# A change to a kernel

A Trainium2 kernel in Tile. Each change is traced through the code before it is run; then its result is given, and at the end why.

## The reference

~~~python
import numpy as np
import jax
import jax.numpy as jnp
def _softmax(x, axis=-1):
    return jax.nn.softmax(x, axis=axis)
def _gelu(x):
    return jax.nn.gelu(x, approximate=True)
def _silu(x):
    return jax.nn.silu(x)
def _sigmoid(x):
    return jax.nn.sigmoid(x)
def _layernorm(x, axis=-1, eps=1e-05):
    m = jnp.mean(x, axis=axis, keepdims=True)
    v = jnp.var(x, axis=axis, keepdims=True)
    return (x - m) / jnp.sqrt(v + eps)
def _scatter_add(tgt, idx, src, axis=0):
    return tgt.at[idx].add(src)
def _segment_sum(src, seg, n):
    return jax.ops.segment_sum(src, seg, n)
kernel_name = 'mk_recurrent_d1_jaxref_r8_1856e0'
def setup_inputs(seed: int=0):
    np.random.seed(seed)
    _w = jnp.asarray
    def _L0_attn_setup():
        import math
        import jax, jax.numpy as jnp
        import numpy as np
        N_HEADS = 32
        ALIBI_BIAS_MAX = 8
        def _alibi_slopes(n_heads, alibi_bias_max=8):
            _n = 2 ** math.ceil(math.log2(n_heads))
            m = jnp.arange(1, _n + 1, dtype=jnp.float32) * (alibi_bias_max / _n)
            slopes = 1.0 / jnp.power(2.0, m)
            if _n != n_heads:
                slopes = jnp.concatenate([slopes[1::2], slopes[::2]])[:n_heads]
            return slopes
        key = jax.random.key(seed)
        k1, k2, k3 = jax.random.split(key, 3)
        B, S, D = (1, 256, 512)
        x = jax.random.normal(k1, (B, S, D), dtype=jnp.float32)
        w_qkv = jax.random.normal(k2, (3 * D, D), dtype=jnp.float32) * 0.02
        b_qkv = jnp.zeros((3 * D,), dtype=jnp.float32)
        w_out = jax.random.normal(k3, (D, D), dtype=jnp.float32) * 0.02
        b_out = jnp.zeros((D,), dtype=jnp.float32)
        return {'x': x, 'w_qkv': w_qkv, 'b_qkv': b_qkv, 'w_out': w_out, 'b_out': b_out}
    _L0_attn_in = _L0_attn_setup()
    def _L0_ffn_setup():
        import jax, jax.numpy as jnp
        import numpy as np
        _TRIPLES = [(1, 2, 3), (1, 4, 5), (1, 7, 6), (2, 4, 6), (2, 5, 7), (3, 4, 7), (3, 6, 5)]
        def _oct_struct():
            S = np.zeros((8, 8, 8), np.float32)
            S[0, 0, 0] = 1.0
            for i in range(1, 8):
                S[0, i, i] = 1.0
                S[i, 0, i] = 1.0
                S[i, i, 0] = -1.0
            for a, b, c in _TRIPLES:
                for x, y, z in ((a, b, c), (b, c, a), (c, a, b)):
                    S[x, y, z] = 1.0
                    S[y, x, z] = -1.0
            return jnp.asarray(S)
        S_OCT = _oct_struct()
        N_EMBD = 512
        HIDDEN = 1366
        def ternary_dequant(W):
            scale = jnp.mean(jnp.abs(W))
            Wq = scale * jnp.clip(jnp.round(W / scale), -1.0, 1.0)
            return W + jax.lax.stop_gradient(Wq - W)
        def oct_ternary_linear(xp, W):
            Wq = ternary_dequant(W)
            M = jnp.einsum('jik,jod->koid', S_OCT, Wq)
            return jnp.einsum('...id,koid->...ko', xp, M)
        key = jax.random.key(seed)
        k1, k2, k3, k4 = jax.random.split(key, 4)
        B, T = (2, 256)
        d8, h8 = (N_EMBD // 8, HIDDEN // 8)
        std_in = 1.0 / np.sqrt(N_EMBD)
        std_h = 1.0 / np.sqrt(HIDDEN)
        return {'x': jax.random.normal(k1, (B, T, N_EMBD), jnp.float32), 'w_gate': jax.random.normal(k2, (8, h8, d8), jnp.float32) * std_in, 'w_up': jax.random.normal(k3, (8, h8, d8), jnp.float32) * std_in, 'w_down': jax.random.normal(k4, (8, d8, h8), jnp.float32) * std_h}
    _L0_ffn_in = _L0_ffn_setup()
    _d = {'L0_attn_x': _L0_attn_in['x'], 'L0_attn_w_qkv': _L0_attn_in['w_qkv'], 'L0_attn_b_qkv': _L0_attn_in['b_qkv'], 'L0_attn_w_out': _L0_attn_in['w_out'], 'L0_attn_b_out': _L0_attn_in['b_out'], 'L0_ffn_w_gate': _L0_ffn_in['w_gate'], 'L0_ffn_w_up': _L0_ffn_in['w_up'], 'L0_ffn_w_down': _L0_ffn_in['w_down']}
    _x0 = _d['L0_attn_x']
    _d['L0_attn_x'] = jax.random.normal(jax.random.fold_in(jax.random.key(seed), 1), (2, 1024, 512), dtype=_x0.dtype)
    del _x0
    return _d
def reference(L0_attn_x, L0_attn_w_qkv, L0_attn_b_qkv, L0_attn_w_out, L0_attn_b_out, L0_ffn_w_gate, L0_ffn_w_up, L0_ffn_w_down):
    def _L0_attn_ref(x, w_qkv, b_qkv, w_out, b_out):
        import math
        import jax, jax.numpy as jnp
        import numpy as np
        N_HEADS = 32
        ALIBI_BIAS_MAX = 8
        def _alibi_slopes(n_heads, alibi_bias_max=8):
            _n = 2 ** math.ceil(math.log2(n_heads))
            m = jnp.arange(1, _n + 1, dtype=jnp.float32) * (alibi_bias_max / _n)
            slopes = 1.0 / jnp.power(2.0, m)
            if _n != n_heads:
                slopes = jnp.concatenate([slopes[1::2], slopes[::2]])[:n_heads]
            return slopes
        B, S, D = x.shape
        H = N_HEADS
        hd = D // H
        qkv = jnp.einsum('bsd,od->bso', x, w_qkv) + b_qkv
        q, k, v = jnp.split(qkv, 3, axis=-1)
        q = q.reshape(B, S, H, hd)
        k = k.reshape(B, S, H, hd)
        v = v.reshape(B, S, H, hd)
        scale = 1.0 / math.sqrt(hd)
        scores = jnp.einsum('bqhd,bkhd->bhqk', q, k) * scale
        slopes = _alibi_slopes(H, ALIBI_BIAS_MAX)
        positions = jnp.arange(1 - S, 1, dtype=jnp.float32)
        alibi = slopes[:, None] * positions[None, :]
        scores = scores + alibi[None, :, None, :]
        causal = jnp.arange(S)[:, None] >= jnp.arange(S)[None, :]
        scores = jnp.where(causal[None, None, :, :], scores, jnp.float32(-1000000000.0))
        attn = jax.nn.softmax(scores, axis=-1)
        out = jnp.einsum('bhqk,bkhd->bqhd', attn, v).reshape(B, S, D)
        return jnp.einsum('bsd,od->bso', out, w_out) + b_out
    def _L0_ffn_ref(x, w_gate, w_up, w_down):
        import jax, jax.numpy as jnp
        import numpy as np
        _TRIPLES = [(1, 2, 3), (1, 4, 5), (1, 7, 6), (2, 4, 6), (2, 5, 7), (3, 4, 7), (3, 6, 5)]
        def _oct_struct():
            S = np.zeros((8, 8, 8), np.float32)
            S[0, 0, 0] = 1.0
            for i in range(1, 8):
                S[0, i, i] = 1.0
                S[i, 0, i] = 1.0
                S[i, i, 0] = -1.0
            for a, b, c in _TRIPLES:
                for x, y, z in ((a, b, c), (b, c, a), (c, a, b)):
                    S[x, y, z] = 1.0
                    S[y, x, z] = -1.0
            return jnp.asarray(S)
        S_OCT = _oct_struct()
        N_EMBD = 512
        HIDDEN = 1366
        def ternary_dequant(W):
            scale = jnp.mean(jnp.abs(W))
            Wq = scale * jnp.clip(jnp.round(W / scale), -1.0, 1.0)
            return W + jax.lax.stop_gradient(Wq - W)
        def oct_ternary_linear(xp, W):
            Wq = ternary_dequant(W)
            M = jnp.einsum('jik,jod->koid', S_OCT, Wq)
            return jnp.einsum('...id,koid->...ko', xp, M)
        B, T, D = x.shape
        xp = x.reshape(B, T, 8, D // 8)
        gate = oct_ternary_linear(xp, w_gate).reshape(B, T, -1)
        up = oct_ternary_linear(xp, w_up).reshape(B, T, -1)
        h = jax.nn.silu(gate) * up
        hp = h.reshape(B, T, 8, h.shape[-1] // 8)
        out = oct_ternary_linear(hp, w_down).reshape(B, T, D)
        return out
    x = L0_attn_x
    xn = _layernorm(x, axis=-1)
    s = _L0_attn_ref(xn, L0_attn_w_qkv, L0_attn_b_qkv, L0_attn_w_out, L0_attn_b_out)
    g = _silu(_L0_ffn_ref(xn, L0_ffn_w_gate, L0_ffn_w_up, L0_ffn_w_down))
    x = x + s * g
    return x
_drawn_inputs = setup_inputs
def setup_inputs(seed=0):
    import zlib
    import numpy as np
    out = dict(_drawn_inputs(seed))
    spreads = {'L0_attn_b_qkv': (0.0, 0.8), 'L0_attn_b_out': (0.0, 0.8)}
    factors = {'L0_attn_w_qkv': 8.0,
     'L0_attn_w_out': 8.0,
     'L0_ffn_w_gate': 5.778,
     'L0_ffn_w_up': 5.581,
     'L0_ffn_w_down': 5.571}
    for name, (base, spread) in spreads.items():
        noise = np.random.default_rng([zlib.crc32(name.encode()), seed]).standard_normal(out[name].shape)
        drawn = base * np.exp(spread * noise) if base else spread * noise
        out[name] = jnp.asarray(drawn.astype(out[name].dtype))
    for name, factor in factors.items():
        out[name] = (out[name] * factor).astype(out[name].dtype)
    return out
~~~

## The kernel

This version passes the check below. Parts that the changes do not touch are left out, as marked.

~~~python
from contextlib import ExitStack
import numpy as np
import concourse.bass as bass
import concourse.tile as tile
from concourse import mybir
from concourse.masks import make_identity
from concourse._compat import with_exitstack
F32 = mybir.dt.float32
F32R = mybir.dt.float32r
BF16 = mybir.dt.bfloat16
AF = mybir.ActivationFunctionType
ALU = mybir.AluOpType
AX = mybir.AxisListType
PSUM = bass.MemoryType.PSUM
DRAM = bass.MemoryType.DRAM
P = 128
B, S, D = 2, 1024, 512
NT = B * S
H, HD = 32, 16
NG = H // 4
KD = D // P
C8, H8 = D // 8, 170
HID = 8 * H8
NM = (HID + P - 1) // P
EPS = 1e-5
BIG = 1e30
ROW_M, ROW_A = 16, 17
NR = 128
_TRIPLES = [(1, 2, 3), (1, 4, 5), (1, 7, 6), (2, 4, 6), (2, 5, 7), (3, 4, 7), (3, 6, 5)]
# ... lines 30 to 45 left out
TERMS = octonion_terms()
class InOrder:
    def __init__(self, tc, engine, held):
        self._tc, self._engine, self._held = tc, engine, held
    def __getattr__(self, name):
        issue = getattr(self._engine, name)
        def held(*args, **kwargs):
            ins = issue(*args, **kwargs)
            return self._tc.keep_in_program_order(ins) if self._held else ins
        return held
# ... lines 56 to 74 left out
):
    nc = tc.nc
    held = [True]
    act_, dve_, pool_, sp_ = (
        InOrder(tc, engine, held) for engine in (nc.scalar, nc.vector, nc.gpsimd, nc.sync)
    )
    def pe(ins):
        return tc.keep_in_program_order(ins)
    NP = NG // 2
    VC = HD + 1
    TT = NT // P
    const = ctx.enter_context(tc.tile_pool(name="const", bufs=1))
    dram = ctx.enter_context(tc.tile_pool(name="dram", bufs=1, space=DRAM))
    spill = ctx.enter_context(tc.tile_pool(name="spill", bufs=2, space=DRAM))
    aw = ctx.enter_context(tc.tile_pool(name="aw", bufs=1))
    wqp = ctx.enter_context(tc.tile_pool(name="wqp", bufs=1))
    stg = ctx.enter_context(tc.tile_pool(name="stg", bufs=2))
    vp = ctx.enter_context(tc.tile_pool(name="vp", bufs=2))
    pp = ctx.enter_context(tc.tile_pool(name="pp", bufs=3))
    op = ctx.enter_context(tc.tile_pool(name="op", bufs=2))
    wk = ctx.enter_context(tc.tile_pool(name="wk", bufs=2))
    ps_e = ctx.enter_context(tc.tile_pool(name="ps_e", bufs=3, space=PSUM))
    ps_x = ctx.enter_context(tc.tile_pool(name="ps_x", bufs=2, space=PSUM))
    ps_o = ctx.enter_context(tc.tile_pool(name="ps_o", bufs=1, space=PSUM))
    ps_m = ctx.enter_context(tc.tile_pool(name="ps_m", bufs=2, space=PSUM))
    ident = const.tile([P, P], F32, name="ident")
    make_identity(nc, ident)
    eps = const.tile([P, 1], F32, name="eps")
    dve_.memset(eps, EPS)
    ones = const.tile([64, P], F32, name="ones")
    dve_.memset(ones, 1.0)
    xnT = const.tile([P, KD, NT], F32, name="xnT")
    att = dram.tile([TT, P, D], F32, name="att")
    proj = dram.tile([TT, P, D], F32, name="proj")
    al_dram = dram.tile([2, H, S], F32, name="al_dram")
    signs_dram = dram.tile([2, 64, HID], F32, name="signs_dram")
    mw = dram.tile([NM, P, 4, P], F32, name="mw")
    wq_raw, wq_tiles = {}, {}
    def load_wq(gp, eng):
        t = wqp.tile([P, 2, KD, 2, 4, 32], F32, tag="wqr", name=f"wqr_{gp[0]}_{gp[1]}")
        for n in range(2):
            eng.dma_start(
                out=t[:, n].rearrange("p k w h e -> p (k w h e)"), in_=wqk[2 * gp[1] + n]
            )
        wq_raw[gp] = t
    def compact_wq(gp):
        t = wq_raw.pop(gp)
        w = wqp.tile([P, KD, 2, P], F32, tag="wq", name=f"wq_{gp[0]}_{gp[1]}")
        for n in range(2):
            for k in range(KD):
                pool_.tensor_copy(
                    w[:, k, :, n * 64 : (n + 1) * 64].rearrange("p w (h d) -> p w h d", d=HD),
                    t[:, n, k, :, :, 0:HD],
                )
        wq_tiles[gp] = w
    q_ring, k_ring = [], []
    def add_ring(pool, qs, ks):
        for n in range(qs):
            q = pool.tile([P, 4, 512], F32R, name=f"q_stack{len(q_ring)}")
            pool_.memset(q[64:128].bitcast(F32), 0.0)
            pool_.memset(q[64:66].bitcast(F32), 1.0)
            q_ring.append(q)
        for n in range(ks):
            k = pool.tile([P, 4, 512], F32R, name=f"k_stack{len(k_ring)}")
            eng = dve_ if len(k_ring) < 2 else pool_
            eng.memset(k[64:128].bitcast(F32), -1.0)
            k_ring.append(k)
    wv_tiles = {}
    def load_wv(n):
        w = wqp.tile([P, KD, D // 2], F32, tag="wv", name=f"wv_{n}")
        sp_.dma_start(
            out=w,
            in_=wv.rearrange("(k p) n -> p k n", p=P)[:, :, n % 2 * 256 : n % 2 * 256 + 256],
        )
        wv_tiles[n] = w
    bqk_sb = aw.tile([P, 2, NP], F32, name="bqk_sb")
    bv_sb = aw.tile([P, D], F32, name="bv_sb")
    mask = aw.tile([P, 512], F32, name="mask")
    bo_sb = aw.tile([P, D], F32, name="bo_sb")
    scale = {n: aw.tile([P, 3], F32, name=f"sc_{n}") for n in "gud"}
    early = ctx.enter_context(tc.tile_pool(name="early", bufs=1))
    wop = ctx.enter_context(tc.tile_pool(name="wop", bufs=1))
    wo_sb = []
    x_tiles = {}
    def load_x(t, eng):
        tag = ("ot", "ot", "oT", "oT", "y", "y", "posb", "scr")[t if t < 8 else 2 + t % 4]
        xt = wk.tile([P, D], F32, tag=tag, name=f"xt_{t}", bufs=1 if t in (6, 7) else 2)
        eng.dma_start(out=xt, in_=x[t * P : (t + 1) * P, :])
        x_tiles[t] = xt
    warm = wk.tile([64, 1], F32, tag="rs1", name="warm")
# ... lines 165 to 177 left out
    al_sb = stg.tile([P, S], F32, tag="st", name="al_sb")[0:H, :]
    pool_.dma_start(out=al_sb, in_=calibi)
    pool_.dma_start(out=mask, in_=cmask)
    pool_.dma_start(out=bv_sb, in_=bv.partition_broadcast(P))
# ... lines 182 to 184 left out
    def measure(t, n):
        if t % n == 0:
            moments[t // n * n] = wk.tile([P, n, 2], F32, tag=f"mv{n}", name=f"mv_{t}")
        mv = moments[t // n * n]
        st = wk.tile([P, 6], F32, tag="lst", name=f"lst_{t}")
        dve_.bn_stats(st, x_tiles[t])
        dve_.bn_aggr(mv[:, t % n, :], st)
    def root(t, n):
        mv = moments[t]
        sd = wk.tile([P, n], F32, tag=f"sd{n}", name=f"sd_{t}")
        act_.activation(sd, mv[:, :, 1], AF.Sqrt, bias=eps)
        rs = wk.tile([P, n], F32, tag=f"rs{n}", name=f"rs_{t}")
        dve_.reciprocal(rs, sd)
        nb = wk.tile([P, n], F32, tag=f"nb{n}", name=f"nb_{t}")
        dve_.scalar_tensor_tensor(nb, mv[:, :, 0], -1.0, rs, ALU.mult, ALU.mult)
        moments[t] = rs, nb
    def normal(t, n):
        rs, nb = moments[t // n * n]
        i = t % n
        xt = x_tiles.pop(t)
        act_.activation(
            xt, xt, AF.Identity, bias=nb[:, i : i + 1], scale=rs[:, i : i + 1]
        )
        xn_tiles[t] = xt
    ident16 = aw.tile([P, P], BF16, name="ident16")
    mask16 = aw.tile([P, 2, P], BF16, name="mask16")
    def make_mask():
        make_identity(nc, ident16)
        pool_.memset(mask16, 0.0)
        pool_.affine_select(
            out=mask16,
            in_=mask16,
            pattern=[[0, 2], [1, P]],
            compare_op=ALU.is_ge,
            fill=-BIG,
            base=0,
            channel_multiplier=-1,
        )
    assert all(j == i ^ k for (i, k), (j, _) in TERMS.items())
    sgn = {n: const.tile([P, 4, 8], F32, name=f"sgn_{n}") for n in "id"}
    def make_signs():
        for n, term in (("i", lambda r, c: TERMS[r, c][1]), ("d", lambda r, c: TERMS[c, r][1])):
            pool_.memset(sgn[n], 1.0)
            for row in range(8):
                for col in range(8):
                    if term(row, col) < 0:
                        lo = (row % 2) * 64
                        pool_.memset(sgn[n][lo : lo + 64, row // 2, col : col + 1], -1.0)
    w_tiles = {}
    def load_weight(src, name, eng):
        home, tag = (pp, "p") if name == "g" else (vp, "v")
        w = home.tile([P, 8, H8], F32, tag=tag, name=f"w_{name}")
        eng.dma_start(out=w[0:64].rearrange("p j o -> p (j o)"), in_=src)
        pairs = src.rearrange("p (j s o) -> p j s o", s=2, o=H8)
        swapped = w[64:128].rearrange("p (j s) o -> p j s o", s=2)
        for n in range(2):
            eng.dma_start(out=swapped[:, :, n, :], in_=pairs[:, :, 1 - n, :])
        w_tiles[name] = w
    def ternary_sum(name):
        w = w_tiles[name][0:64].rearrange("p j o -> p (j o)")
        part = wk.tile([64, 1], F32, tag="wsum", name=f"wsum_{name}")
        dve_.tensor_reduce(part, w, AX.X, ALU.add, apply_absolute_value=True)
        w_tiles[name, "sum"] = part
    def ternary_total(name):
        tot = ps_m.tile([P, 512], F32, tag="m", name=f"tot_{name}")
        part = w_tiles.pop((name, "sum"))
        pe(nc.tensor.matmul(tot[:, 0:1], lhsT=ones, rhs=part, start=True, stop=True))
        sc = scale[name]
        n = 1.0 / (64 * HID)
        dve_.tensor_scalar_mul(sc[:, 0:1], tot[:, 0:1], n)
        dve_.tensor_scalar_mul(sc[:, 1:2], sc[:, 0:1], 0.5)
        dve_.tensor_scalar_mul(sc[:, 2:3], sc[:, 0:1], -0.5)
    def ternary_signs(name):
        w = w_tiles[name].rearrange("p j o -> p (j o)")
        sc = scale[name]
        q = wop.tile([P, HID], F32, tag="wo", name=f"q_{name}")
        dve_.tensor_scalar(q, w, sc[:, 2:3], None, ALU.is_lt)
        dve_.scalar_tensor_tensor(w, w, sc[:, 1:2], q, ALU.is_gt, ALU.subtract)
    def keep_signs(n, name):
        sp_.dma_start(
            out=signs_dram[n], in_=w_tiles[name][0:64].rearrange("p j o -> p (j o)")
        )
    nat = {}
    def expand_down(kp, half):
        if half == 0:
            nat[kp] = wop.tile([P, 8, H8], F32, tag="wo", name=f"m_d_{kp}")
        for k in range(4 * half, 4 * half + 4):
            act_.activation(
                nat[kp][:, k, :],
                w_tiles["d"][:, k ^ kp * 2, :],
                AF.Identity,
                scale=sgn["d"][:, kp, k : k + 1],
            )
    def turn_down(kp, first):
        m = nat[kp].rearrange("p k o -> p (k o)")
        last = min(first + 4, NM)
        pt = ps_m.tile([P, 4, P], F32, tag="m", name=f"ptd_{kp}_{first}")
# ... lines 282 to 284 left out
        md = wk.tile([P, 4, P], F32R, tag="ot", name=f"md_{kp}_{first}")
# ... lines 286 to 295 left out
    def alibi_parts():
        for n in range(2):
            home, tag = (stg, "st") if n else (wop, "wo")
            part = home.tile([P, S], F32R, tag=tag, name=f"al_{n}")[0:H, :]
            if n == 0:
                dve_.tensor_copy(part, al_sb)
                high = part
            else:
                dve_.tensor_tensor(part, al_sb, high.bitcast(F32), ALU.subtract)
            sp_.dma_start(out=al_dram[n], in_=part.bitcast(F32))
    def norm_item(t):
        pt = ps_m.tile([P, KD, P], F32, tag="m", name=f"ptx_{t}")
        xn = xn_tiles.pop(t)
        for c in range(KD):
            pe(nc.tensor.transpose(pt[:, c, :], xn[:, c * P : (c + 1) * P], ident))
        act_.copy(xnT[:, :, t * P : (t + 1) * P], pt)
    def q_of(b, g, half):
        return q_ring[(2 * (b * NG + g) + half) % 4]
    def k_of(b, g, half):
        return k_ring[(2 * (b * NG + g) + half) % 5]
    v_tiles, parts = {}, {}
    def begin_v(b, hh):
        v_tiles[b, hh] = vp.tile([P, 8, 16 * VC + 16], F32, tag="v", name=f"v_{b}_{hh}")
        pool_.memset(v_tiles[b, hh], 1.0)
    def v_items(b, hh):
        box = {}
        def product(kt, c):
            if (b, hh) not in v_tiles:
                begin_v(b, hh)
            if c == 0:
                box[kt] = ps_m.tile([P, 512], F32, tag="m", name=f"pv_{b}_{hh}_{kt}")
# ... lines 327 to 352 left out
    def qk_items(b, gp):
        box = {}
        def product(which, c, kt):
            if (which, c, kt) == (0, 0, 0):
                if (b, gp) not in wq_tiles:
                    compact_wq((b, gp))
                parts[b, gp] = [
                    spill.tile([2, P, S], F32, tag=f"sp{w}", name=f"sp_{b}_{gp}_{w}")
                    for w in range(2)
                ]
            if kt == 0:
                box["ps"] = ps_m.tile([P, 512], F32, tag="m", name=f"pqk_{b}_{gp}_{which}_{c}")
# ... lines 365 to 380 left out
            st = stg.tile([P, 2, 512], F32R, tag="st", name=f"st_{b}_{gp}_{which}_{c}")
# ... lines 382 to 396 left out
        ]
    def heads(t, l, g, first, n):
        lo = (g % 2) * 64
        return t[l, lo : lo + 64, first : first + n].rearrange("(h d) n -> d h n", d=HD)
    def fill_k(b, g, half):
        k = k_of(b, g, half)
        for r in range(4):
            sp_.dma_start(
                out=k[r * HD : (r + 1) * HD].bitcast(F32),
                in_=heads(parts[b, g // 2][1], r % 2, g, half * 512, 512),
            )
        sp_.dma_start(
            out=k[64:66].bitcast(F32),
            in_=al_dram[:, 4 * g : 4 * g + 4, half * 512 : half * 512 + 512],
        )
    def fill_q(b, g, half):
        q = q_of(b, g, half)
        for r in range(4):
            sp_.dma_start(
                out=q[r * HD : (r + 1) * HD].bitcast(F32),
                in_=heads(parts[b, g // 2][0], r // 2, g, half * 512, 512),
            )
    def max_items(b, g, qc):
        tiles = {}
        def begin():
            for name in ("left", "mx")[1 - qc :]:
                tiles[name] = wk.tile([P, 4, 4], F32, tag=name, name=f"{name}_{b}_{g}_{qc}")
        def products(tl, first, count, c, n):
            ps = ps_x.tile([P, 512], F32, tag="x", name=f"s1_{b}_{g}_{4 * qc + tl}_{c}_{first}")
            for j in range(count):
                pe(
                    nc.tensor.matmul(
                        ps[:, j * n : (j + 1) * n],
                        lhsT=q_of(b, g, qc)[0 : NR - 2, first + j, tl * P : (tl + 1) * P],
                        rhs=k_of(b, g, c)[0 : NR - 2, first + j, :n],
                        start=True,
                        stop=True,
                    )
                )
            return ps[:, 0 : count * n].rearrange("p (h n) -> p h n", n=n)
        def left(tl, i):
            if (tl, i) == (0, 0):
                begin()
            ps = products(tl, i, 1, 0, 512)
            dve_.tensor_reduce(tiles["left"][:, tl, i : i + 1], ps, AX.X, ALU.max)
        def diagonal(tl, first, count):
            if (qc, tl, first) == (0, 0, 0):
                begin()
            n = (tl + 1) * P
            ps = products(tl, first, count, qc, n)
            block = ps[:, :, tl * P : n]
            dve_.tensor_tensor(
                block,
                block,
                mask[:, 384:512].rearrange("p (h n) -> p h n", h=1).to_broadcast([P, count, P]),
                ALU.add,
            )
            dve_.tensor_reduce(
                tiles["mx"][:, tl, first : first + count], ps, AX.X, ALU.max
            )
        items = []
        for tl in range(4):
            if qc:
                for i in range(4):
                    items.append((1, 512, False, lambda tl=tl, i=i: left(tl, i)))
            count = (4, 2, 1, 1)[tl]
            for i in range(0, 4, count):
                items.append(
                    (
                        count,
                        (tl + 1) * P,
                        True,
                        lambda tl=tl, i=i, count=count: diagonal(tl, i, count),
                    )
                )
        return items, tiles
    def split_max(b, g, qc, tiles):
        mx = tiles["mx"]
        if qc:
            dve_.tensor_tensor(mx, mx, tiles["left"], ALU.max)
        rm = wk.tile([P, 4, 2, 4], F32, tag="rm", name=f"rm_{b}_{g}_{qc}")
        tiles["rm"] = rm
        dve_.tensor_copy(rm[:, :, 0, :].bitcast(F32R), mx)
        dve_.tensor_tensor(rm[:, :, 1, :], mx, rm[:, :, 0, :], ALU.subtract)
    def place_max(b, g, qc, tiles):
        q = q_of(b, g, qc)
        ps = ps_m.tile([P, 512], F32, tag="m", name=f"pm_{b}_{g}_{qc}")
        for tl in range(4):
            pe(
                nc.tensor.transpose(
                    ps[0:8, tl * P : (tl + 1) * P],
                    tiles["rm"][:, tl].rearrange("p l h -> p (l h)"),
                    ident,
                )
            )
        mr = wk.tile([8, 512], F32R, tag="mr", name=f"mr_{b}_{g}_{qc}", bufs=1)
        act_.copy(mr, ps[0:8, :])
        for n in range(2):
            pool_.dma_start(
                out=q[NR - 2 + n : NR - 1 + n].bitcast(F32),
                in_=mr[4 * n : 4 * n + 4, :].bitcast(F32),
            )
    p_tiles, po_tiles = {}, {}
    def cells_of(qc):
        d = 4 * qc
        return [((kt, 0, 512),) for kt in range(d)] + [
            ((d, 0, 512),),
            ((d + 1, 0, 384), (d + 3, 384, 128)),
            ((d + 2, 0, 256),),
        ]
    def banks_of(qc):
        found = []
        for n, cell in enumerate(cells_of(qc)):
            if cell[0][2] == 256:
                for i in (0, 2):
                    found.append((n, i, [(cell[0][0], i + j, 256 * j, 256) for j in range(2)]))
            else:
                for i in range(4):
                    found.append((n, i, [(kt, i, c0, w) for kt, c0, w in cell]))
        return found
    def exp_step(b, g, qc, n, i, pieces):
        q = q_of(b, g, qc)
        if i == 0:
            p_tiles[b, g, qc, n] = pp.tile(
                [P, 4, 512], F32, tag="p", name=f"p_{b}_{g}_{qc}_{n}"
            )
        ps = ps_e.tile([P, 512], F32, tag="e", name=f"s2_{b}_{g}_{qc}_{n}_{i}")
        for kt, h, c0, w in pieces:
            pe(
                nc.tensor.matmul(
                    ps[:, c0 : c0 + w],
                    lhsT=k_of(b, g, kt // 4)[0:NR, h, kt % 4 * P : (kt % 4 + 1) * P],
                    rhs=q[0:NR, h, 512 - w : 512],
                    start=(c0 == 0),
                    stop=(kt < 4 * qc),
                )
            )
        return ps
    def mask_step(ps, pieces):
        if len(pieces) == 1:
            out, rhs = ps[:, 0:P], mask16[:, 0, :]
        else:
            step = pieces[1][2]
            out = ps.rearrange("p (c n) -> p c n", n=P)[:, 0 :: step // P, :]
            rhs = mask16
        pe(nc.tensor.matmul(out, lhsT=ident16, rhs=rhs, start=False, stop=True))
    def exp_of(b, g, qc, n, i, ps):
        p = p_tiles[b, g, qc, n].rearrange("p h n -> p (h n)")
        c = i * 512 if n < 4 * qc + 2 else i * 256
        act_.activation(p[:, c : c + 512], ps, AF.Exp, scale=0.25)
    def value_step(b, g, qc, n, cell):
        last = 4 * qc + 2
        if n == 0:
            po_tiles[b, g, qc] = ps_o.tile([P, 512], F32, tag="po", name=f"po_{b}_{g}_{qc}")
        po = po_tiles[b, g, qc]
        v = v_tiles[b, g // 4]
        p = p_tiles.pop((b, g, qc, n)).rearrange("p h n -> p (h n)")
        part = 256 if n == last else 512
        for kt, c0, w in cell:
            for i in range(4):
                h = (g % 4) * 4 + i
                pe(
                    nc.tensor.matmul(
                        po[32 * i : 32 * i + 32, 512 - w : 512],
                        lhsT=v[:, kt, h * VC : h * VC + 32],
                        rhs=p[:, i * part + c0 : i * part + c0 + w],
                        start=(n == 0),
                        stop=(n == last),
                    )
                )
        if n == last:
            posb = wk.tile([P, 512], F32, tag="posb", name=f"posb_{b}_{g}_{qc}", bufs=1)
            act_.copy(posb, po)
            po_tiles[b, g, qc] = posb
    def normalise(b, g, qc):
        posb = po_tiles.pop((b, g, qc))
        o = op.tile([P, 4, 64], F32, tag="o", name=f"o_{b}_{g}_{qc}")
        pt = ps_m.tile([P, 4, 4, 32], F32, tag="m", name=f"pt_{b}_{g}_{qc}")
        for tl in range(4):
# ... lines 576 to 582 left out
        rl = wk.tile([P, 4, 4, 1], F32, tag="rl", name=f"rl_{b}_{g}_{qc}")
# ... lines 584 to 594 left out
    def out_items(b, qc):
        turned, fetched, box = {}, {}, {}
        def fetch(t):
            ot = wk.tile([P, D], F32, tag="ot", name=f"ot_{b}_{t}")
            sp_.dma_start(out=ot, in_=att[b * (S // P) + t])
            fetched[t] = ot
        def turn(t):
            ot = fetched.pop(t)
            turned_out[0] += 1
            pt = ps_m.tile([P, 512], F32, tag="m", name=f"pot_{b}_{t}")
# ... lines 605 to 612 left out
            oT = wk.tile([P, KD, P], F32, tag="oT", name=f"oT_{b}_{t}")
            act_.copy(oT.rearrange("p c q -> p (c q)"), pt)
            turned[t] = oT
        def product(t, c):
            n = b * (S // P) + t
            if c == 0:
                box["now"] = ps_m.tile([P, 512], F32, tag="m", name=f"pout_{n}")
# ... lines 620 to 631 left out
            y = wk.tile([P, D], F32, tag="y", name=f"y_{n}")
            dve_.tensor_tensor(y, ps, bo_sb, ALU.add)
            sp_.dma_start(out=proj[n], in_=y)
        def first():
            fetch(4 * qc)
            fetch(4 * qc + 1)
        def go_on(t):
            if t % 4 < 2:
                fetch(t + 2)
            turn(t + 1)
# ... lines 642 to 652 left out
    units = [(b, g, qc) for b in range(B) for g in range(NG) for qc in range(2)]
    units[-2:] = units[:-3:-1]
    NU = len(units)
# ... lines 656 to 658 left out
    for _, _, qc in units:
# ... lines 660 to 669 left out
    side = []
    def add(items, first, last, ok):
        first, last = max(first, -1), max(last, -1)
        lo, hi = (at[u] if u >= 0 else int(u * size[1]) for u in (first, last))
        total = sum(it[0] for it in items)
        done = 0
        for it in items:
            side.append((lo + (hi - lo) * done / total, ok, it))
            done += it[0]
    E, V, M = [0], [0], [0]
# ... lines 680 to 683 left out
    def unit_of(lst, n):
        return lst[n][0] if n < len(lst) else NU
# ... lines 686 to 708 left out
        for n, qc in enumerate((0, 1) if b + 1 < B else (1, 0)):
# ... lines 710 to 720 left out
    def weights_left():
        return "weights" not in known
    def waits_x():
        return any(it[2] == "x" or it[2] and it[2][0] == "n" for it in behind)
# ... lines 725 to 742 left out
    def put(items):
        lead_in.extend((-1, None, it) for it in items)
    def quick(emit):
        lead_in.append((-1, None, (0, emit, "none")))
    def later(emit, model=None, need=None, cost=0, kind="none"):
        behind.append((emit, model, need, cost, kind, int(begin[0] * (size[0] + size[1]) / 2)))
    def set_known(key, t):
        known[key] = t
    def load_later(w, name):
        later(
            lambda: load_weight(w, name, act_),
            lambda: set_known(("l", name), now[0] + 9000),
            ("k", name),
        )
    begin = [0]
    def weight(name):
        later(
            lambda: ternary_sum(name),
            lambda: set_known(("s", name), run_dve(now[0], 1600)),
            ("l", name),
        )
        later(lambda: ternary_total(name), None, ("s", name), 60)
        later(
            lambda: ternary_signs(name),
            lambda: set_known(("w", name), run_dve(now[0] + 200, 3000)),
        )
    def spread(kp, half):
        later(
            lambda: expand_down(kp, half),
            lambda: set_known(
                ("e", kp), run_act(max(now[0], known["w", "d"]), 1300)
            ),
        )
# ... lines 776 to 794 left out
    def load_wo():
        wo_sb.append(wop.tile([P, KD, D], F32, tag="wo", name="wo_sb"))
        pool_.dma_start(out=bo_sb, in_=bo.partition_broadcast(P))
        pool_.dma_start(out=wo_sb[0], in_=wo.rearrange("(k p) n -> p k n", p=P))
    idle = ps_e.tile([P, 512], F32, tag="e", name="idle")
    for n in range(20):
        pe(nc.tensor.matmul(idle[:, 0:P], lhsT=ones, rhs=ones, start=True, stop=True))
    qk, vs = qk_items(0, 0), v_items(0, 0)
    def tokens(t):
        measure(t, 1)
        root(t, 1)
        normal(t, 1)
    def norm_of(t):
        put([(436, lambda: norm_item(t), "t", ("n", t))])
    make_mask()
    compact_wq((0, 0))
    add_ring(early, 1, 0)
    make_signs()
    load_weight(wg, "g", pool_)
    known.update({("n", t): 7500 + 1600 * t for t in range(8)})
    known.update({("l", "g"): 40000})
# ... lines 816 to 857 left out
    later(load_wo)
    side = [(d, ok or (lambda: True), it) for d, ok, it in lead_in + side]
    done_qk = [0]
    SWITCH = {
        ("R", "V"): 95,
        ("F", "V"): 95,
        ("B", "V"): 95,
        ("V", "R"): 200,
        ("V", "F"): 100,
        ("V", "B"): 95,
        ("R", "B"): 60,
        ("F", "B"): 95,
        ("B", "R"): 105,
        ("B", "F"): 50,
    }
    SOON = 80
    RUN = 1800
    HELD = 1e12
    now, kind = [0.0], ["F"]
    act, dve = [0.0], [0.0]
    e_free, x_free, m_free = [0.0] * 3, [0.0] * 2, [0.0] * 2
    o_free = [0.0]
    p_ready, placed, fill_at = {}, {}, []
    link = [0.0]
    turns, norms, masks = [], [], []
    S_ = [0]
    def take(pool):
        pool.sort()
        return pool
    def run_pe(k, ready, cost):
        now[0] = max(ready, now[0] + SWITCH.get((kind[0], k), 0)) + cost
        kind[0] = k
    def run_act(t, cost):
        act[0] = max(act[0], t) + cost
        return act[0]
    def run_dve(t, cost):
        dve[0] = max(dve[0], t) + cost
        return dve[0]
    qk_done = []
    def try_fill():
        n, part = divmod(fills[0], 4)
        if n >= B * NG or len(qk_done) <= (n // 2 + 1 if n > 1 else part // 2):
            return
        if unit_of(exps, E[0]) < 2 * (n - 2) + (0, 1, 2, 2)[part]:
            return
        (fill_q if part % 2 else fill_k)(n // NG, n % NG, part // 2)
        fills[0] += 1
        link[0] = max(now[0], link[0], qk_done[n // 2 + 1 if n > 1 else part // 2]) + 4500
        fill_at.append(link[0] + 2500)
    def try_fetch():
        for n, k in enumerate(fetches):
            if k in fetched or k not in stored or stored[k] > now[0]:
                continue
            if turned_out[0] == 4 * n:
                fetches[k]()
                fetched[k] = now[0] + 6000
    def next_max(pos):
        if M[0] == len(maxs):
            return []
        u, n, count, heads_in, cost, diagonal, emit = maxs[M[0]]
        fill = 4 * (u // 2) + 1 + 2 * units[u][2]
        if fills[0] <= fill or n == 0 and u >= 2 and u - 2 not in placed:
            return []
        def go():
            emit()
            M[0] += 1
            run_pe("R", ready, heads_in * max(cost * 0.417 + 18, 108))
            end = run_dve(
                now[0] + 150,
                heads_in * cost * 1.04 + 70 + (heads_in * 135 + 70) * diagonal,
            )
            take(x_free)[0] = end + 60
            if n == count - 1:
                split_max(*units[u], mtiles[u])
                turns.append((u, run_dve(end, 500) + 100))
        mpos = at[u] + (at[u + 1] - at[u]) * n / count
        lead = size[1] + size[0] * 0.6
        ready = max(fill_at[fill], min(x_free))
        return [(ready, 4 if mpos < pos + lead else 5.5, 0, go)]
    def next_exp():
        if E[0] == len(exps):
            return []
        u, n, i, pieces = exps[E[0]]
        diagonal = n >= 4 * units[u][2]
        if u not in placed or V[0] < cells_at[u] + n - 2:
            return []
        def after(ps):
            exp_of(*units[u], n, i, ps)
            end = run_act(now[0] + 150, 510)
            e_free[e_free.index(HELD)] = end + 60
            if i == (3 if len(pieces) == 1 or pieces[0][3] == 384 else 2):
                p_ready[cells_at[u] + n] = end + 60
        def go():
            ps = exp_step(*units[u], n, i, pieces)
            E[0] += 1
            run_pe("R", ready, sum(max(w * 0.417 + 18, 108) for _, _, _, w in pieces))
            take(e_free)[0] = HELD
            if diagonal:
                masks.append((ps, pieces, after))
            else:
                after(ps)
        ready = max(placed[u] if n == 0 and i == 0 else 0, min(e_free))
        return [(ready, 5, 0, go)] if ready < HELD else []
    def next_turn():
        found = []
        if turns:
            u, t = turns[0]
            def go(u=u):
                turns.pop(0)
                place_max(*units[u], mtiles[u])
                run_pe("F", ready, 436)
                take(m_free)[0] = run_act(now[0] + 150, 500)
                placed[u] = m_free[0] + 3500
            ready = max(t, min(m_free))
            found.append((ready, 1, 0, go))
        if norms:
            u, t = norms[0]
            def go(u=u):
                norms.pop(0)
                normalise(*units[u])
                run_pe("F", t2, 436)
                take(m_free)[0] = run_dve(now[0] + 150, 600)
                stored[units[u]] = m_free[0] + 5000
            t2 = max(t, min(m_free))
            found.append((t2, 2, 0, go))
        return [f for f in found if f[0] < HELD]
    def next_value():
        if V[0] == len(vals) or V[0] not in p_ready or not V[0] and S_[0] < head_v:
            return []
        u, n, cell = vals[V[0]]
        last = 4 * units[u][2] + 2
        def go():
            value_step(*units[u], n, cell)
            V[0] += 1
            run_pe("V", ready, sum(w * 1.668 + 40 for _, _, w in cell))
            if n == last:
                o_free[0] = run_act(now[0] + 200, 500)
                norms.append((u, o_free[0] + 100))
        ready = max(p_ready[V[0]], o_free[0] if n == 0 else 0)
        if n % 2 == 0 and n < last and V[0] + 2 >= E_cell():
            ready = max(ready, p_ready.get(V[0] + 1, HELD) - 800)
        return [(ready, 0, 0, go)] if ready < HELD else []
    def E_cell():
        if E[0] == len(exps):
            return 0
        u, n, i, _ = exps[E[0]]
        return cells_at[u] + n
    def next_side(pos):
        if S_[0] == len(side):
            return []
        due, ok, (cost, emit, what, *need) = side[S_[0]]
        if not ok():
            return []
        def go():
            emit()
            S_[0] += 1
            if cost:
                run_pe("F", ready, cost)
            if what == "none":
                return
            if HELD not in m_free:
                take(m_free)[0] = HELD
            if what is None:
                return
            if what == "v":
                end = run_dve(now[0] + 150, 350)
            elif what == "qk":
                end = run_dve(run_act(now[0] + 150, 600), 700)
                done_qk[0] += 1
                if done_qk[0] == 2 or done_qk[0] % 4 == 0:
                    qk_done.append(end + 4000)
            elif what == "t":
                end = run_act(now[0] + 150, 500)
            else:
                end = run_dve(now[0] + 150, 600)
            m_free[m_free.index(HELD)] = end + 60
        ready = 0 if HELD in m_free or not cost else min(m_free)
        for k in need:
            ready = max(ready, known[k] + 100)
        return [(ready, 3 if pos >= due else 7, cost, go)]
    def next_behind(pos):
        if not behind or behind[0][5] > pos:
            return []
        emit, model, need, cost, what, _ = behind[0]
        def go():
            behind.pop(0)
            emit()
            if model:
                model()
            if not cost:
                return
            run_pe("F", ready, cost)
            if what == "t":
                take(m_free)[0] = run_act(now[0] + 150, 500)
        ready = known.get(need, 0) + 100
        if cost:
            ready = max(ready, 0 if what == "none" and HELD in m_free else min(m_free))
        return [(ready, 0.5 if not cost else 4.5, 0, go)] if ready < HELD else []
    def step():
        pos = at[NU + 1]
        if E[0] < len(exps):
            pos = at[exps[E[0]][0]] + 512 * (E[0] - banks_at[exps[E[0]][0]])
        def soon(found):
            return [f for f in found if f[0] <= now[0] + SOON and f[1] < 7]
        scores = next_max(pos) + next_exp()
        scores.sort(key=lambda f: (max(f[0], now[0] + SOON), f[1]))
        if kind[0] == "R" and soon(scores):
            scores[0][3]()
            return True
        if masks:
            ps, pieces, after = masks.pop(0)
            mask_step(ps, pieces)
            run_pe("B", 0, 55 * len(pieces) + 5)
            after(ps)
            return True
        rest = next_value() + next_turn() + next_side(pos) + next_behind(pos)
        rest.sort(key=lambda f: (max(f[0], now[0] + SOON), f[1]))
        if soon(rest) and (left[0] > 0 or not soon(scores)):
            left[0] -= rest[0][2]
            rest[0][3]()
            return True
        left[0] = RUN
        found = soon(scores) or scores + rest
        if not found:
            return False
        min(found, key=lambda f: (f[0] + (300 if f[1] == 7 else 0), f[1]))[3]()
        return True
    w_again = []
    def fetch_signs():
        w_again.append(wqp.tile([P, 8, H8], F32, tag="wqr", name="w_again_0"))
        w_again.append(vp.tile([P, 8, H8], F32, tag="v", name="w_again_1"))
        for n, w in enumerate(w_again):
            pairs = signs_dram[n].rearrange("p (j s o) -> p j s o", s=2, o=H8)
            swapped = w[64:128].rearrange("p (j s) o -> p j s o", s=2)
            sp_.dma_start(out=w[0:64].rearrange("p j o -> p (j o)"), in_=signs_dram[n])
            for m in range(2):
                sp_.dma_start(out=swapped[:, :, m, :], in_=pairs[:, :, 1 - m, :])
    left = [RUN]
# ... lines 1096 to 1105 left out
    for t in [
# ... lines 1107 to 1113 left out
        vp.tile([P, 4, 3 * P], F32R, tag="v", name="fw_7"),
    ] + [pp.tile([P, 4, 512], F32R, tag="p", name=f"fw_{n}") for n in (8, 9, 10)]:
# ... lines 1116 to 1118 left out
    def split(tb):
# ... lines 1120 to 1122 left out
        else:
            if "odd" not in halves:
                halves["odd"] = (
                    wqp.tile([P, KD, 512], F32R, tag="wqr", name="xh_odd"),
                    vp.tile([P, KD, 512], F32R, tag="v", name="xl_odd"),
# ... lines 1128 to 1132 left out
    def load_fw(mt):
        fs = min(P, HID - mt * P)
        sp_.dma_start(out=fw[mt][:fs, 8:12, :].bitcast(F32), in_=mw[mt, 0:fs])
# ... lines 1136 to 1151 left out
    def gate_up(tb, mt):
        fs = min(P, HID - mt * P)
        pg = ps_x.tile([P, 512], F32, tag="x", name=f"pg_{tb}_{mt}")
        pu = ps_x.tile([P, 512], F32, tag="x", name=f"pu_{tb}_{mt}")
        for n0, ps in ((0, pg), (4, pu)):
# ... lines 1157 to 1167 left out
        sg = wk.tile([P, 512], F32, tag="oT", name=f"sg_{tb}_{mt}")
        act_.activation(sg[:fs, :], pg[:fs, :], AF.Silu, scale=scale["g"][:fs, 0:1])
        h = wk.tile([P, 512], F32, tag="y", name=f"h_{tb}_{mt}")
# ... lines 1171 to 1174 left out
        hs = home.tile([P, 2, 512], F32R, tag=tag, name=f"hs_{tb}_{mt}")
# ... lines 1176 to 1178 left out
    def down(tb, mts):
        if mts[0] == 0:
            homes = [(ps_m, "m")] * 2 if tb % 2 else [(ps_e, "e"), (ps_o, "po")]
            homes += [(ps_e, "e")] * 2
            downs[tb] = [
                home.tile([P, 512], F32, tag=tag, name=f"pd_{tb}_{st}")
# ... lines 1185 to 1202 left out
        for st, pd in enumerate(downs[tb]):
            n = tb * 4 + st
            ga = wk.tile([P, D], F32, tag="oT", name=f"ga_{n}")
            act_.activation(ga, pd, AF.Silu, scale=scale["d"][:, 0:1])
            y = wk.tile([P, D], F32, tag="y", name=f"y2_{n}")
# ... lines 1208 to 1211 left out
    def load_rest(tb):
        s_tiles[:] = [bv_sb, mask] + [
            wk.tile([P, D], F32, tag=tag, name=f"s_{tag}_{tb}", bufs=1) for tag in ("scr", "posb")
        ]
        for st in range(4):
            sp_.dma_start(out=s_tiles[st], in_=proj[tb * 4 + st])
        sp_.dma_start(
            out=wo_sb[0],
            in_=x[tb * 512 : (tb + 1) * 512, :].rearrange("(s p) n -> p s n", p=P),
        )
# ... lines 1222 to 1291 left out
def kernel(**inputs):
# ... lines 1293 to 1296 left out
    for name, v in _layout(inputs).items():
        v = np.ascontiguousarray(v)
        arrays[f"in_{name}_dram"] = v
        args.append(
            nc.dram_tensor(
# ... lines 1302 to 1304 left out
    args.append(nc.dram_tensor("out_0_dram", (NT, D), F32, kind="ExternalOutput").ap())
# ... lines 1306 to 1310 left out
~~~

## The check

Each version is built for the chip and then run in the instruction-level simulator with its race detector on. The run must end, and the outputs must be finite and agree with the reference within bounds. A version can fail by a data race, a semaphore race, a deadlock, NaN or inf, wrong values, a read of memory that it has not written, or a refusal by the build. The simulator fills memory that was never written with NaN and refuses most reads of bytes that still belong to an earlier tile. Tile gives a tile its slot at its first write; tiles of one tag take their slots in the order in which the code first writes them, while other ready work may be reordered; a deadlock over slots is found when the kernel is built. The race detector takes semaphore waits and drains, with what follows from them, as order. Queue order serves between TensorE's matmuls and transposes, except in the row-tile case below; on another engine it does not order a compute instruction's write after an earlier compute instruction's read, whatever the distance. It also counts as data races, when nothing orders them, two engines on one PSUM bank and 32-partition quadrant, reads included; two matmuls from different row tiles of one tiling mode into one bank and quadrant; and two Pool instructions in which different Q7 cores both read or both write the same 16 partitions, the cores being counted from each operand's start partition. A wait on an engine's compute instruction covers its earlier compute instructions. Most reads of SBUF or PSUM bytes last written under another tensor's name are refused, padding included.

## Change 1, to the kernel above

~~~diff
--- before.py
+++ after.py
@@ -206,20 +206,6 @@
             xt, xt, AF.Identity, bias=nb[:, i : i + 1], scale=rs[:, i : i + 1]
         )
         xn_tiles[t] = xt
-    ident16 = aw.tile([P, P], BF16, name="ident16")
-    mask16 = aw.tile([P, 2, P], BF16, name="mask16")
-    def make_mask():
-        make_identity(nc, ident16)
-        pool_.memset(mask16, 0.0)
-        pool_.affine_select(
-            out=mask16,
-            in_=mask16,
-            pattern=[[0, 2], [1, P]],
-            compare_op=ALU.is_ge,
-            fill=-BIG,
-            base=0,
-            channel_multiplier=-1,
-        )
     assert all(j == i ^ k for (i, k), (j, _) in TERMS.items())
     sgn = {n: const.tile([P, 4, 8], F32, name=f"sgn_{n}") for n in "id"}
     def make_signs():
@@ -438,7 +424,7 @@
             if (tl, i) == (0, 0):
                 begin()
             ps = products(tl, i, 1, 0, 512)
-            dve_.tensor_reduce(tiles["left"][:, tl, i : i + 1], ps, AX.X, ALU.max)
+            dve_.tensor_reduce(tiles["left"][:, i, tl : tl + 1], ps, AX.X, ALU.max)
         def diagonal(tl, first, count):
             if (qc, tl, first) == (0, 0, 0):
                 begin()
@@ -452,7 +438,7 @@
                 ALU.add,
             )
             dve_.tensor_reduce(
-                tiles["mx"][:, tl, first : first + count], ps, AX.X, ALU.max
+                tiles["mx"][:, first : first + count, tl], ps, AX.X, ALU.max
             )
         items = []
         for tl in range(4):
@@ -474,27 +460,20 @@
         mx = tiles["mx"]
         if qc:
             dve_.tensor_tensor(mx, mx, tiles["left"], ALU.max)
-        rm = wk.tile([P, 4, 2, 4], F32, tag="rm", name=f"rm_{b}_{g}_{qc}")
+        rm = wk.tile([P, 2, 4, 4], F32, tag="rm", name=f"rm_{b}_{g}_{qc}")
         tiles["rm"] = rm
-        dve_.tensor_copy(rm[:, :, 0, :].bitcast(F32R), mx)
-        dve_.tensor_tensor(rm[:, :, 1, :], mx, rm[:, :, 0, :], ALU.subtract)
+        dve_.tensor_copy(rm[:, 0].bitcast(F32R), mx)
+        dve_.tensor_tensor(rm[:, 1], mx, rm[:, 0], ALU.subtract)
     def place_max(b, g, qc, tiles):
         q = q_of(b, g, qc)
         ps = ps_m.tile([P, 512], F32, tag="m", name=f"pm_{b}_{g}_{qc}")
-        for tl in range(4):
-            pe(
-                nc.tensor.transpose(
-                    ps[0:8, tl * P : (tl + 1) * P],
-                    tiles["rm"][:, tl].rearrange("p l h -> p (l h)"),
-                    ident,
-                )
-            )
-        mr = wk.tile([8, 512], F32R, tag="mr", name=f"mr_{b}_{g}_{qc}", bufs=1)
-        act_.copy(mr, ps[0:8, :])
+        pe(nc.tensor.transpose(ps[0:32, 0:P], tiles["rm"].rearrange("p l h t -> p (l h t)"), ident))
+        mr = wk.tile([32, P], F32R, tag="mr", name=f"mr_{b}_{g}_{qc}", bufs=1)
+        act_.copy(mr, ps[0:32, 0:P])
         for n in range(2):
             pool_.dma_start(
                 out=q[NR - 2 + n : NR - 1 + n].bitcast(F32),
-                in_=mr[4 * n : 4 * n + 4, :].bitcast(F32),
+                in_=mr[16 * n : 16 * n + 16, :].bitcast(F32),
             )
     p_tiles, po_tiles = {}, {}
     def cells_of(qc):
@@ -528,22 +507,29 @@
                     lhsT=k_of(b, g, kt // 4)[0:NR, h, kt % 4 * P : (kt % 4 + 1) * P],
                     rhs=q[0:NR, h, 512 - w : 512],
                     start=(c0 == 0),
-                    stop=(kt < 4 * qc),
+                    stop=True,
                 )
             )
         return ps
-    def mask_step(ps, pieces):
-        if len(pieces) == 1:
-            out, rhs = ps[:, 0:P], mask16[:, 0, :]
-        else:
-            step = pieces[1][2]
-            out = ps.rearrange("p (c n) -> p c n", n=P)[:, 0 :: step // P, :]
-            rhs = mask16
-        pe(nc.tensor.matmul(out, lhsT=ident16, rhs=rhs, start=False, stop=True))
     def exp_of(b, g, qc, n, i, ps):
         p = p_tiles[b, g, qc, n].rearrange("p h n -> p (h n)")
         c = i * 512 if n < 4 * qc + 2 else i * 256
         act_.activation(p[:, c : c + 512], ps, AF.Exp, scale=0.25)
+    def cut(b, g, qc, n):
+        p = p_tiles[b, g, qc, n].rearrange("p h n -> p (h n)")
+        width = 256 if n == 4 * qc + 2 else 512
+        pieces = p[:, 0 : 4 * width].rearrange("p (h n) -> p h n", n=width)
+        for c in (0, 384) if n == 4 * qc + 1 else (0,):
+            block = pieces[:, :, c : c + P]
+            pool_.affine_select(
+                out=block,
+                in_=block,
+                pattern=[[0, 4], [1, P]],
+                compare_op=ALU.is_ge,
+                fill=0.0,
+                base=0,
+                channel_multiplier=-1,
+            )
     def value_step(b, g, qc, n, cell):
         last = 4 * qc + 2
         if n == 0:
@@ -806,7 +792,6 @@
         normal(t, 1)
     def norm_of(t):
         put([(436, lambda: norm_item(t), "t", ("n", t))])
-    make_mask()
     compact_wq((0, 0))
     add_ring(early, 1, 0)
     make_signs()
@@ -861,29 +846,23 @@
     SWITCH = {
         ("R", "V"): 95,
         ("F", "V"): 95,
-        ("B", "V"): 95,
         ("V", "R"): 200,
         ("V", "F"): 100,
-        ("V", "B"): 95,
-        ("R", "B"): 60,
-        ("F", "B"): 95,
-        ("B", "R"): 105,
-        ("B", "F"): 50,
     }
     SOON = 80
     RUN = 1800
     HELD = 1e12
     now, kind = [0.0], ["F"]
-    act, dve = [0.0], [0.0]
+    act, dve, pool = [0.0], [0.0], [0.0]
     e_free, x_free, m_free = [0.0] * 3, [0.0] * 2, [0.0] * 2
     o_free = [0.0]
     p_ready, placed, fill_at = {}, {}, []
     link = [0.0]
-    turns, norms, masks = [], [], []
+    turns, norms = [], []
     S_ = [0]
-    def take(pool):
-        pool.sort()
-        return pool
+    def take(frees):
+        frees.sort()
+        return frees
     def run_pe(k, ready, cost):
         now[0] = max(ready, now[0] + SWITCH.get((kind[0], k), 0)) + cost
         kind[0] = k
@@ -944,20 +923,19 @@
         def after(ps):
             exp_of(*units[u], n, i, ps)
             end = run_act(now[0] + 150, 510)
-            e_free[e_free.index(HELD)] = end + 60
+            take(e_free)[0] = end + 60
             if i == (3 if len(pieces) == 1 or pieces[0][3] == 384 else 2):
+                if diagonal:
+                    cut(*units[u], n)
+                    end = pool[0] = max(pool[0], end + 60) + (1300 if n % 4 == 1 else 650)
                 p_ready[cells_at[u] + n] = end + 60
         def go():
             ps = exp_step(*units[u], n, i, pieces)
             E[0] += 1
             run_pe("R", ready, sum(max(w * 0.417 + 18, 108) for _, _, _, w in pieces))
-            take(e_free)[0] = HELD
-            if diagonal:
-                masks.append((ps, pieces, after))
-            else:
-                after(ps)
+            after(ps)
         ready = max(placed[u] if n == 0 and i == 0 else 0, min(e_free))
-        return [(ready, 5, 0, go)] if ready < HELD else []
+        return [(ready, 5, 0, go)]
     def next_turn():
         found = []
         if turns:
@@ -965,9 +943,10 @@
             def go(u=u):
                 turns.pop(0)
                 place_max(*units[u], mtiles[u])
-                run_pe("F", ready, 436)
-                take(m_free)[0] = run_act(now[0] + 150, 500)
-                placed[u] = m_free[0] + 3500
+                run_pe("F", ready, 109)
+                take(m_free)[0] = run_act(now[0] + 150, 200)
+                pool[0] = max(pool[0], m_free[0]) + 1000
+                placed[u] = pool[0] + 2500
             ready = max(t, min(m_free))
             found.append((ready, 1, 0, go))
         if norms:
@@ -1063,12 +1042,6 @@
         scores.sort(key=lambda f: (max(f[0], now[0] + SOON), f[1]))
         if kind[0] == "R" and soon(scores):
             scores[0][3]()
-            return True
-        if masks:
-            ps, pieces, after = masks.pop(0)
-            mask_step(ps, pieces)
-            run_pe("B", 0, 55 * len(pieces) + 5)
-            after(ps)
             return True
         rest = next_value() + next_turn() + next_side(pos) + next_behind(pos)
         rest.sort(key=lambda f: (max(f[0], now[0] + SOON), f[1]))
~~~

### Trace

1. Hunks in order.
 - `ident16`, `mask16`, `make_mask` and its call go. Pool `aw` shrinks.
 - `left` and `mx` ([P,4,4]) change index order from [tile, head] to [head, tile].
 - `rm` becomes [P,2,4,4]. `place_max` makes one transpose into `ps[0:32, 0:P]` (tag "m"), `mr` becomes [32,128], and two DMAs fill q rows 126 and 127.
 - `exp_step` gets `stop=True`, and `mask_step` goes.
 - `cut` is added: Pool `affine_select` in place on the p tile (tag "p").
 - The scheduling model loses kind "B" and `masks`, and gains the list `pool`. `take` has its argument renamed.
 - `next_exp` calls `after` at once. `next_turn` and `step` change costs and lose the mask branch.

2. Do the names removed leave readers? `ident16` and `mask16` were read in `mask_step`, which is gone with its only printed caller. `masks` is gone from both `go` in `next_exp` and `step`. The new local `pool = [0.0]` does not hide a printed use, since `add_ring(pool, ...)` has its own parameter and `take` now says `frees`. `next_max` calls `take(x_free)` only.

3. Max layout. With qc=0, tl=0, first=0, count=4, `tiles["mx"][:, 0:4, 0]` is [P,4] with step 4, and ps is [P,4,128] reduced along X. For tl=1, count 2 writes heads 0:2 and 2:4. For tl=3, count 1 writes each head. All 16 entries are written. For qc=1, `left` writes `[:, i, tl : tl + 1]` for all 16 pairs, so the elementwise max joins equal indices.

4. Split and transpose. `rm[:, 0]` and `rm[:, 1]` are contiguous [P,4,4] blocks, both written before the transpose. Flattening "l h t" gives 32 columns, where column 16l + 4h + t becomes a PSUM partition. The output [32,128] lies in one quadrant of one bank, and the ScalarE copy reads exactly those 32 partitions. The first case is partition 0 (high part, head 0, tile 0), a middle one is 6 (head 1, tile 2), and the last is 31 (low part, head 3, tile 3).

5. DMA. Source `mr[16n : 16n + 16, :]` runs over 16 partitions of 128 elements, 2048 in all. The destination row is [1,4,512], also 2048. Element (4h+t, c) meets h*512 + t*128 + c, which is the right query. Partition steps sit in dim 0 of each side, as the DMA rule requires. The nominal shapes [16,128] and [1,4,512] differ. The passing code joined [4,512] to [1,4,512], but that alone does not prove that this split is accepted. The Trainium skill does not say how the builder compares shapes, so a small build risk remains.

6. Does `stop=True` harm the shared banks? For n = 4qc+1 the first matmul clears the bank's bits and sets columns 0:384. The second, start=False, writes 384:512 where the bits are clear and overwrites. The two-head banks do the same with 0:256 and 256:512. PSUM — Partial Sum Buffer states that the last flag has no observable effect, so the sums hold.

7. Does `cut` reach the proper columns? The p tile has keys on partitions and queries in the free dimension. The condition is query - key >= 0, with `channel_multiplier=-1` and pattern `[1, P]`.
 - n=4qc: width 512, block 0:128, key tile d against queries 0:128 of the chunk. Right.
 - n=4qc+1: `q[..., 128:512]` for tile d+1 starts at column 0, and tile d+3 with the last 128 queries sits at 384. Both are cut.
 - n=4qc+2: width 256, heads at 256h, tile d+2 against queries 256:512. Block 0:128 is the diagonal.
The last case is called after i=2, the others after i=3, when all four heads have their exponentials. Every selected byte is written.

8. Is `cut` legal and ordered? The operand is SBUF F32, so Pool may touch it. Input and output have the same partitions, so each Q7 core handles its own. Tile sees the exp write, then the in-place write, then the matmul read in `value_step`, and places waits. `cut` is issued before `p_ready` admits the value step. On Pool its neighbours include the max DMAs and memsets, all held in program order. Each waits only on earlier-emitted work, and p slots are still limited by `V[0] < cells_at[u] + n - 2`. No cycle shows.

9. What values does the exponential now take? Formerly a masked score received -1e30 before `AF.Exp`. Now `act_.activation(p[:, c : c + 512], ps, AF.Exp, scale=0.25)` runs on future keys too. The subtracted maximum, from `diagonal`, still adds `mask[:, 384:512]` and so bounds causal keys only. Does the difference stay below about 88.7, the fp32 limit of exp?

10. Numbers. The reference's first slope is 1/2^0.25 = 0.841. Query 0 against key 127 of its own tile gains 0.841 * 127 = 106.8 from ALiBi alone. The QK part adds spread: w_qkv has deviation 0.16, so q and k have about 0.16 * sqrt(512) = 3.6, and a 16-term dot product divided by 4 has about 13. For query 0 the maximum is just its own score. Keys 100 to 127 therefore have exponents around 84 to 107, plus or minus about 18. Many exceed 88.7 in head 0, in every tile and batch. Other steep heads (slope 0.71 gives 90) join, and the spread adds more.

11. The result of those exponentials is +inf in p. `cut` selects 0.0 over those places, and a true select drops them, so the value matmul would see finite data. The off-diagonal columns of each cell are wholly causal and stay at or below about 1. Hence the output itself may be right, but inf does arise on the way, in the ScalarE result of the first diagonal cell of unit 0. A simulator that demands finite instruction results stops there. The Trainium skill does not say how a select treats inf.

12. Weighing. Layouts, PSUM bits, coverage, ordering and names close. The one certain event is overflow of exp on unmasked future keys, met in the first unit on every schedule. Whether it counts rests on the check of intermediate values. The DMA shape pairing is a lesser risk. The forecast is inf on the way, with a real chance that the select hides it and the version passes.

Verdict before the run: it produces NaN or inf (chance of passing: 40 in 100).

### Result

The version produced NaN or inf.

~~~text
NonfiniteError: dt.float32@s2_0_0_0_0_0_677_set:[[512, 128], [1, 512]]_acted has 267 nonfinite elements, 0.40740966796875%
~~~

## Trying a fix

Steps 10 and 11 found it: 267 elements of `s2_0_0_0_0_0`, 0.407 % of 128 by 512, are nonfinite after `AF.Exp`. `cut` comes too late. A repair must bound scores before the exponential in every diagonal bank; all pass through `exp_of`.

~~~diff
--- before.py
+++ after.py
@@ -515,4 +515,6 @@
         p = p_tiles[b, g, qc, n].rearrange("p h n -> p (h n)")
         c = i * 512 if n < 4 * qc + 2 else i * 256
+        if n >= 4 * qc:
+            dve_.tensor_scalar(ps, ps, 256.0, None, ALU.min)
         act_.activation(p[:, c : c + 512], ps, AF.Exp, scale=0.25)
     def cut(b, g, qc, n):
~~~

The bound of 256 makes the largest exponential exp(64), about 6e27, which is finite. Causal scores lie near or below zero after the maximum is subtracted, so they keep their values, and `cut` still zeroes the rest. Tile orders matmul, VectorE and ScalarE on the bank. The emission order is unchanged, which limits the deadlock risk. What remains is a fault in `cut` or in a later phase that the early stop hid. Chance of passing: 84 in 100.

The patched version stopped with an error in the simulator.

~~~text
RuntimeError: I-703: start=False matmul into s2_0_0_0_1_0_701 outside an open accumulation group in that PSUM bank (none started, already stopped, or the data belongs to another group): missing start=True?
~~~

### A second try, on top of the first

The first fault is gone: the run is past the exponential of `s2_0_0_0_0_0` and stops at a fault it hid. `s2_0_0_0_1_0` is head 0 of the second cell, ((1, 0, 384), (3, 384, 128)). Its first matmul has start=True and, through the new line `stop=True`, closes the group. The second has `start=(c0 == 0)`, False at c0=384, and so finds no open group. Step 6 weighed the chip's bits, not the simulator's group. The 256-column pairs of the third cell have the same slip. One repair is to stop only on a bank's last piece, where c0 + w is 512. A second start=True would clear the bank's bits; here the stop is the line mended.

~~~diff
--- before.py
+++ after.py
@@ -508,5 +508,5 @@
                     rhs=q[0:NR, h, 512 - w : 512],
                     start=(c0 == 0),
-                    stop=True,
+                    stop=(c0 + w == 512),
                 )
             )
~~~

Every bank now has one start, at c0=0, and one stop, on the piece that ends at column 512: single 512 pieces, 384 with 128, and 256 with 256. In the passing kernel the closing mask matmul covered only part of the columns, yet the whole bank was read, so one stop closes it. The diagonal clamp and `cut` at both offsets now run for the first time; a race or wrong value there is the remaining risk. Chance of passing: 86 in 100.

The patched version passed the check.

The last run confirms both repairs together. The clamp bounds scores before `AF.Exp`, and one stop per bank closes its group, so the patch cures the overflow and satisfies the simulator's group rule; the patched version was not run on a chip. As step 6 holds, the last flag has no observable effect on the chip, so the second repair changes no value there and answers only the simulator. It costs one VectorE pass over each diagonal bank, where the 128-column blocks would do. The clamp did not run "for the first time": the run before had passed head 0's exponential through it.

## Why change 1 failed

The message itself gives the first rule: an activation result must be finite, whatever a later instruction overwrites. Before the change, `mask_step` added `-BIG` from `mask16` in PSUM ahead of `exp_of`, so exponentials of future keys became 0.

The second message gives the other rule: in the simulator, a matmul with start=False, issued as here, needs an open group in its bank. Before the change, `stop=(kt < 4 * qc)` left diagonal groups open until the mask matmul closed them.

Whether a chip's output would suffer from the infinities is unclear (not run). The affected elements all lie in the triangle that `cut` fills with 0.0.

The trace in hindsight. The forecast was right. Steps 9 to 11 decided the first fault.

Step 10 does not show its "in every tile and batch". The maximum is query 0's own score only in the first tile; later tiles also have earlier keys. The first message covers one bank, and the others were not reached.

Step 6 answered from the hardware's bits, which make the last flag harmless, and step 12 counted the matter closed. The simulator also follows groups, and there `stop=True` on a bank's first piece was a second fault, hidden by the first.

The first result settles the doubt of step 11: the checker tests the activation before `cut` can act. The doubt of step 5 over [16,128] against [1,4,512] is settled for build and simulator, since the patched version keeps that DMA. Steps 9 and 10 rest partly on `_constants`, left out, for the contents of `mask` and `calibi`; the reference supplied the slope.

To carry over. When a causal mask moves from before an exponential to after it, bound the exponent of the masked elements against the maximum actually subtracted, ALiBi included. A later fill with 0.0 does not help where the check tests each activation result. When the matmul that closed an accumulation group goes, give the stop to the last matmul left in that group, not to every one.
